# A change to a kernel

A Trainium2 kernel in Tile. Each change is traced through the code before it is run; then its result is given, and at the end why.

## The reference

~~~python
import numpy as np
import jax
import jax.numpy as jnp
def _softmax(x, axis=-1):
    return jax.nn.softmax(x, axis=axis)
def _gelu(x):
    return jax.nn.gelu(x, approximate=True)
def _silu(x):
    return jax.nn.silu(x)
def _sigmoid(x):
    return jax.nn.sigmoid(x)
def _layernorm(x, axis=-1, eps=1e-05):
    m = jnp.mean(x, axis=axis, keepdims=True)
    v = jnp.var(x, axis=axis, keepdims=True)
    return (x - m) / jnp.sqrt(v + eps)
def _scatter_add(tgt, idx, src, axis=0):
    return tgt.at[idx].add(src)
def _segment_sum(src, seg, n):
    return jax.ops.segment_sum(src, seg, n)
kernel_name = 'mk_seq_preln_d1_jaxref_r4_f49497'
def setup_inputs(seed: int=0):
    np.random.seed(seed)
    _w = jnp.asarray
    def _L0_attn_setup():
        import jax, jax.numpy as jnp
        import numpy as np
        D_MODEL = 512
        GN_EPS = 1e-05
        key = jax.random.key(seed)
        ks = jax.random.split(key, 6)
        B, T, D = (4, 512, D_MODEL)
        s = 1.0 / np.sqrt(D)
        return {'x': jax.random.normal(ks[0], (B, T, D), dtype=jnp.float32), 'Wr': jax.random.normal(ks[1], (D, D), dtype=jnp.float32) * s, 'Wk': jax.random.normal(ks[2], (D, D), dtype=jnp.float32) * s, 'Wv': jax.random.normal(ks[3], (D, D), dtype=jnp.float32) * s, 'Wo': jax.random.normal(ks[4], (D, D), dtype=jnp.float32) * s, 'decay': jnp.ones((D,), dtype=jnp.float32) * 0.99, 'gn_weight': jnp.ones((D,), dtype=jnp.float32), 'gn_bias': jnp.zeros((D,), dtype=jnp.float32)}
    _L0_attn_in = _L0_attn_setup()
    def _L0_ffn_setup():
        import jax, jax.numpy as jnp
        import numpy as np
        E = 64
        K = 4
        H = 512
        I = 384
        C = 64
        B, S = (1, 512)
        key = jax.random.key(seed)
        ks = jax.random.split(key, 8)
        sh = 1.0 / np.sqrt(H).astype(np.float32)
        si = 1.0 / np.sqrt(I).astype(np.float32)
        return {'x': jax.random.normal(ks[0], (B, S, H), jnp.float32), 'w_router': jax.random.normal(ks[1], (E, H), jnp.float32) * sh, 'w_gate': jax.random.normal(ks[2], (E, H, I), jnp.float32) * sh, 'w_up': jax.random.normal(ks[3], (E, H, I), jnp.float32) * sh, 'w_down': jax.random.normal(ks[4], (E, I, H), jnp.float32) * si, 'w_sh_gate': jax.random.normal(ks[5], (H, I), jnp.float32) * sh, 'w_sh_up': jax.random.normal(ks[6], (H, I), jnp.float32) * sh, 'w_sh_down': jax.random.normal(ks[7], (I, H), jnp.float32) * si}
    _L0_ffn_in = _L0_ffn_setup()
    _d = {'L0_attn_x': _L0_attn_in['x'], 'L0_attn_Wr': _L0_attn_in['Wr'], 'L0_attn_Wk': _L0_attn_in['Wk'], 'L0_attn_Wv': _L0_attn_in['Wv'], 'L0_attn_Wo': _L0_attn_in['Wo'], 'L0_attn_decay': _L0_attn_in['decay'], 'L0_attn_gn_weight': _L0_attn_in['gn_weight'], 'L0_attn_gn_bias': _L0_attn_in['gn_bias'], 'L0_ffn_w_router': _L0_ffn_in['w_router'], 'L0_ffn_w_gate': _L0_ffn_in['w_gate'], 'L0_ffn_w_up': _L0_ffn_in['w_up'], 'L0_ffn_w_down': _L0_ffn_in['w_down'], 'L0_ffn_w_sh_gate': _L0_ffn_in['w_sh_gate'], 'L0_ffn_w_sh_up': _L0_ffn_in['w_sh_up'], 'L0_ffn_w_sh_down': _L0_ffn_in['w_sh_down']}
    _x0 = _d['L0_attn_x']
    _d['L0_attn_x'] = jax.random.normal(jax.random.fold_in(jax.random.key(seed), 1), (2, 1024, 512), dtype=_x0.dtype)
    del _x0
    return _d
def reference(L0_attn_x, L0_attn_Wr, L0_attn_Wk, L0_attn_Wv, L0_attn_Wo, L0_attn_decay, L0_attn_gn_weight, L0_attn_gn_bias, L0_ffn_w_router, L0_ffn_w_gate, L0_ffn_w_up, L0_ffn_w_down, L0_ffn_w_sh_gate, L0_ffn_w_sh_up, L0_ffn_w_sh_down):
    def _L0_attn_ref(x, Wr, Wk, Wv, Wo, decay, gn_weight, gn_bias):
        import jax, jax.numpy as jnp
        import numpy as np
        D_MODEL = 512
        GN_EPS = 1e-05
        B, T, D = x.shape
        r = jax.nn.sigmoid(jnp.einsum('btd,ed->bte', x, Wr))
        k = jnp.einsum('btd,ed->bte', x, Wk)
        v = jnp.einsum('btd,ed->bte', x, Wv)
        d = jax.nn.sigmoid(decay)
        log_decay = jnp.log(jnp.clip(d, 1e-07, None))
        pos = jnp.arange(T, dtype=x.dtype)
        scale = jnp.exp(pos[:, None] * log_decay[None, :])
        scaled = k * v / jnp.clip(scale, 1e-10, None)[None]
        state = jnp.cumsum(scaled, axis=1) * scale[None]
        out = r * state
        mean = jnp.mean(out, axis=(1, 2), keepdims=True)
        var = jnp.mean(jnp.square(out - mean), axis=(1, 2), keepdims=True)
        normed = (out - mean) * jax.lax.rsqrt(var + GN_EPS)
        normed = normed * gn_weight + gn_bias
        return jnp.einsum('btd,ed->bte', normed, Wo)
    def _L0_ffn_ref(x, w_router, w_gate, w_up, w_down, w_sh_gate, w_sh_up, w_sh_down):
        import jax, jax.numpy as jnp
        import numpy as np
        E = 64
        K = 4
        H = 512
        I = 384
        C = 64
        B, S = (1, 512)
        b, s, h = x.shape
        xf = x.reshape(-1, h)
        T = xf.shape[0]
        P = T * K
        logits = xf @ w_router.T
        top_vals, top_idx = jax.lax.top_k(logits, K)
        w_tok = jax.nn.softmax(top_vals.astype(jnp.float32), axis=-1)
        e_flat = top_idx.reshape(-1)
        tok_flat = jnp.repeat(jnp.arange(T), K)
        w_flat = w_tok.reshape(-1)
        order = jnp.argsort(e_flat)
        tok_s = tok_flat[order]
        w_s = w_flat[order]
        counts = jnp.zeros((E,), jnp.int32).at[e_flat].add(1)
        offsets = jnp.cumsum(counts) - counts
        pos = offsets[:, None] + jnp.arange(C)[None, :]
        valid = jnp.arange(C)[None, :] < counts[:, None]
        pos_c = jnp.clip(pos, 0, P - 1)
        tok_ec = tok_s[pos_c]
        w_ec = jnp.where(valid, w_s[pos_c], 0.0)
        x_ec = xf[tok_ec]
        g = jax.nn.silu(jnp.einsum('ech,ehi->eci', x_ec, w_gate))
        u = jnp.einsum('ech,ehi->eci', x_ec, w_up)
        y = jnp.einsum('eci,eih->ech', g * u, w_down)
        contrib = (y * w_ec[..., None]).reshape(-1, h)
        combined = jnp.zeros_like(xf).at[tok_ec.reshape(-1)].add(contrib)
        sg = jax.nn.silu(xf @ w_sh_gate)
        su = xf @ w_sh_up
        combined = combined + sg * su @ w_sh_down
        return combined.reshape(b, s, h)
    x = L0_attn_x
    x = x + _L0_attn_ref(_layernorm(x, axis=-1), L0_attn_Wr, L0_attn_Wk, L0_attn_Wv, L0_attn_Wo, L0_attn_decay, L0_attn_gn_weight, L0_attn_gn_bias)
    x = x + _L0_ffn_ref(_layernorm(x, axis=-1), L0_ffn_w_router, L0_ffn_w_gate, L0_ffn_w_up, L0_ffn_w_down, L0_ffn_w_sh_gate, L0_ffn_w_sh_up, L0_ffn_w_sh_down)
    return x
_drawn_inputs = setup_inputs
def setup_inputs(seed=0):
    import zlib
    import numpy as np
    out = dict(_drawn_inputs(seed))
    spreads = {'L0_attn_decay': (0.9900000095367432, 0.2),
     'L0_attn_gn_weight': (1.0, 0.2),
     'L0_attn_gn_bias': (0.0, 0.1)}
    factors = {}
    for name, (base, spread) in spreads.items():
        noise = np.random.default_rng([zlib.crc32(name.encode()), seed]).standard_normal(out[name].shape)
        drawn = base * np.exp(spread * noise) if base else spread * noise
        out[name] = jnp.asarray(drawn.astype(out[name].dtype))
    for name, factor in factors.items():
        out[name] = (out[name] * factor).astype(out[name].dtype)
    return out
~~~

## The kernel

This version passes the check below.

~~~python
import math
from contextlib import ExitStack
import concourse.bass as bass
import concourse.tile as tile
from concourse import mybir
from concourse.masks import make_identity, make_upper_triangular
from concourse._compat import with_exitstack
F32 = mybir.dt.float32
F32R = mybir.dt.float32r
BF16 = mybir.dt.bfloat16
I32 = mybir.dt.int32
U32 = mybir.dt.uint32
AF = mybir.ActivationFunctionType
ALU = mybir.AluOpType
AX = mybir.AxisListType
PSUM = bass.MemoryType.PSUM
DRAM = bass.MemoryType.DRAM
LN_EPS = 1e-5
GN_EPS = 1e-5
SCALE_MIN = 1e-10
DECAY_MIN = 1e-7
LN2_HI = 0.693359375
LN2_LO = math.log(2.0) - LN2_HI
EXP_TERMS = 10
P = 128
B, T = 2, 1024
N, D, E, I = B * T, 512, 64, 384
K = 4
C = 64
KC = D // P
IC = I // P
G = 512
NT = N // P
NG = N // G
TG = G // P
GB = T // G
TB = T // P
SPARE = C
NW = KC * P
@with_exitstack
def preln_decay_attn_moe_kernel(
    ctx: ExitStack,
    tc: tile.TileContext,
    x: bass.AP,
    w_kvr: bass.AP,
    woT: bass.AP,
    decay: bass.AP,
    gn_w: bass.AP,
    gn_b: bass.AP,
    w_routerT: bass.AP,
    w_gate: bass.AP,
    w_up: bass.AP,
    w_down: bass.AP,
    w_sh_gate: bass.AP,
    w_sh_up: bass.AP,
    w_sh_down: bass.AP,
    out: bass.AP,
):
    nc = tc.nc
    const = ctx.enter_context(tc.tile_pool(name="const", bufs=1))
    small = ctx.enter_context(tc.tile_pool(name="small", bufs=3))
    dram = ctx.enter_context(tc.tile_pool(name="dram", bufs=1, space=DRAM))
    ps_tr = ctx.enter_context(tc.tile_pool(name="ps_tr", bufs=2, space=PSUM))
    ps_mm = ctx.enter_context(tc.tile_pool(name="ps_mm", bufs=5, space=PSUM))
    ps_tab = ctx.enter_context(tc.tile_pool(name="ps_tab", bufs=1, space=PSUM))
    acc = dram.tile([N + SPARE, D], F32, name="acc")
    xn_d = dram.tile([N + SPARE, D], F32, name="xn_d")
    def mm_tile(name):
        return ps_mm.tile([P, 512], F32, tag="mm", name=name)
    def tr_tile(name):
        return ps_tr.tile([P, 4, P], F32, tag="tr", name=name)
    ident = const.tile([P, P], F32, name="ident")
    make_identity(nc, ident)
    eps = const.tile([P, 1], F32, name="eps")
    nc.vector.memset(eps, LN_EPS)
    neg_half = const.tile([P, 1], F32, name="neg_half")
    nc.vector.memset(neg_half, -0.5)
    before = const.tile([P, P], BF16, name="before")
    ones_bf = const.tile([P, P], BF16, name="ones_bf")
    mean_mat = const.tile([P, P], F32, name="mean_mat")
    iota_e = const.tile([P, E], F32, name="iota_e")
    iota_c = const.tile([P, 2, C], F32, name="iota_c")
    tok_1 = const.tile([P, NT], F32, name="tok_1")
    spare_1 = const.tile([P, 1], F32, name="spare_1")
    w_rt = const.tile([P, KC, E], F32, name="w_rt")
    zero = const.tile([P, 1], F32, name="zero")
    nc.vector.memset(zero, 0.0)
    dec = const.tile([P, KC], F32, name="dec")
    gw = const.tile([P, KC], F32, name="gw")
    gb = const.tile([P, KC], F32, name="gb")
    dd = const.tile([P, KC], F32, name="dd")
    xn2T = {}
    xn2pool0 = ctx.enter_context(tc.tile_pool(name="xn2pool0", bufs=1))
    for g in range(GB):
        xn2T[g] = xn2pool0.tile([P, KC, G], F32, tag=f"xn2T_{g}", name=f"xn2T_{g}")
    def row_rstd(var, name):
        ve = small.tile([P, 1], F32, name=f"{name}_ve")
        nc.vector.tensor_scalar(ve, var, LN_EPS, None, ALU.add)
        rstd = small.tile([P, 1], F32, name=f"{name}_rstd")
        nc.gpsimd.tensor_tensor(rstd, ve, neg_half, ALU.pow)
        return rstd
    def row_stats(xt):
        st = small.tile([P, 6], F32, name="ln_st")
        nc.vector.bn_stats(st, xt)
        mv = small.tile([P, 2], F32, name="ln_mv")
        nc.vector.bn_aggr(mv, st)
        return mv[:, 0:1], row_rstd(mv[:, 1:2], "ln")
    def row_norm(xt, dst, mean, rstd):
        nmr = small.tile([P, 1], F32, name="ln_nmr")
        nc.vector.tensor_scalar(nmr, mean, rstd, -1.0, ALU.mult, ALU.mult)
        nc.scalar.activation(dst, xt, AF.Identity, bias=nmr, scale=rstd)
    def mm3(ps, lh, ll, rh, rl, first, last):
        nc.tensor.matmul(ps, lh, rh, start=first, stop=False)
        nc.tensor.matmul(ps, lh, rl, start=False, stop=False)
        nc.tensor.matmul(ps, ll, rh, start=False, stop=last)
    late = tc.alloc_tile_pool(name="late", bufs=1, side="right")
    lio = tc.alloc_tile_pool(name="lio", bufs=2, side="right")
    otp = tc.alloc_tile_pool(name="otp", bufs=10, side="right")
    aw = tc.alloc_tile_pool(name="aw", bufs=1)
    xin = tc.alloc_tile_pool(name="xin", bufs=3)
    xntp = tc.alloc_tile_pool(name="xntp", bufs=2)
    atmp = tc.alloc_tile_pool(name="atmp", bufs=2)
    xts = {}
    X2BUFS = 4
    def load_x(t):
        xt = xin.tile([P, D], F32, tag="x", name=f"x_{t}")
        nc.sync.dma_start(xt, x[t * P : (t + 1) * P, :])
        xts[t] = xt
    w_hl = [aw.tile([P, 2, 3, NW], F32R, tag=f"w_{c}", name=f"w_hl_{c}") for c in range(KC)]
    stages = {}
    def load_w(c):
        kv = otp.tile([P, 2, NW], F32, tag="oT", name=f"stage_kv_{c}")
        nc.sync.dma_start(kv, w_kvr[c, :, 0:2, :])
        r = otp.tile([P, NW], F32, tag="oT", name=f"stage_r_{c}")
        nc.sync.dma_start(r, w_kvr[c, :, 2, :])
        stages[c] = (kv, r)
    def split_w(c, lo_engine):
        kv, r = stages[c]
        nc.scalar.copy(w_hl[c][:, 0, 0:2, :], kv)
        lo_engine.tensor_tensor(w_hl[c][:, 1, 0:2, :], kv, w_hl[c][:, 0, 0:2, :].bitcast(F32), ALU.subtract)
        nc.scalar.copy(w_hl[c][:, 0, 2, :], r)
        lo_engine.tensor_tensor(w_hl[c][:, 1, 2, :], r, w_hl[c][:, 0, 2, :].bitcast(F32), ALU.subtract)
    load_x(0)
    load_x(1)
    load_x(2)
    load_w(0)
    load_x(3)
    nc.gpsimd.dma_start(dec, decay)
    nc.gpsimd.dma_start(gw, gn_w)
    nc.gpsimd.dma_start(gb, gn_b)
    xnTs = {}
    ln1 = {}
    def norm_stats(t):
        ln1[t] = row_stats(xts[t])
    def norm_apply(t):
        row_norm(xts[t], xts[t], *ln1.pop(t))
    def norm_turn(t):
        g, i = divmod(t, TG)
        if i == 0:
            xnTs[g] = xntp.tile([P, 2, KC, G], F32R, tag="xnT", name=f"xnT_{g}")
        xt = xts.pop(t)
        tr = tr_tile("tr_a")
        for c in range(KC):
            nc.tensor.transpose(tr[:, c, :], xt[:, c * P : (c + 1) * P], ident)
        cols = slice(i * P, (i + 1) * P)
        nc.scalar.copy(xnTs[g][:, 0, :, cols], tr)
        nc.vector.tensor_tensor(
            xnTs[g][:, 1, :, cols], tr, xnTs[g][:, 0, :, cols].bitcast(F32), ALU.subtract
        )
    for t in range(TG):
        norm_stats(t)
        if t > 0:
            norm_apply(t - 1)
            norm_turn(t - 1)
        if t == 0:
            split_w(0, nc.gpsimd)
        if t == 1:
            load_x(TG)
        if t == 2:
            load_x(TG + 1)
    norm_apply(TG - 1)
    norm_turn(TG - 1)
    z = small.tile([P, KC], F32, name="z")
    nc.vector.tensor_scalar(z, dec, -1.0, 80.0, ALU.mult, ALU.min)
    nc.vector.tensor_scalar(z, z, -80.0, None, ALU.max)
    n_i = small.tile([P, KC], I32, name="n_i")
    nc.vector.tensor_scalar(n_i, z, 1.0 / math.log(2.0), None, ALU.mult)
    n_f = small.tile([P, KC], F32, name="n_f")
    nc.vector.tensor_copy(n_f, n_i)
    f = small.tile([P, KC], F32, name="f")
    nc.vector.scalar_tensor_tensor(f, n_f, -LN2_HI, z, ALU.mult, ALU.add)
    nc.vector.scalar_tensor_tensor(f, n_f, -LN2_LO, f, ALU.mult, ALU.add)
    pow2 = small.tile([P, KC], I32, name="pow2")
    nc.vector.tensor_scalar(pow2, n_f, 127.0, float(1 << 23), ALU.add, ALU.mult)
    nc.vector.tensor_scalar(dd, f, 1.0 / math.factorial(EXP_TERMS), None, ALU.mult)
    for i in range(EXP_TERMS - 1, 0, -1):
        nc.vector.scalar_tensor_tensor(dd, dd, 1.0 / math.factorial(i), f, ALU.add, ALU.mult)
    nc.vector.scalar_tensor_tensor(dd, dd, 1.0, pow2.bitcast(F32), ALU.add, ALU.mult)
    nc.vector.tensor_scalar(dd, dd, 1.0, None, ALU.add)
    nc.vector.reciprocal(dd, dd)
    nc.vector.tensor_scalar(dd, dd, DECAY_MIN, None, ALU.max)
    before_f = otp.tile([P, P], F32, tag="oT", name="before_f")
    make_upper_triangular(nc, before_f, val=1.0, diag=False)
    nc.vector.tensor_copy(before, before_f)
    nc.vector.memset(ones_bf, 1.0)
    nc.vector.memset(mean_mat, 1.0 / P)
    nc.gpsimd.iota(
        iota_e, [[1, E]], base=0, channel_multiplier=0, allow_small_or_imprecise_dtypes=True
    )
    any_iota = dict(allow_small_or_imprecise_dtypes=True)
    nc.gpsimd.iota(iota_c, [[0, 2], [1, C]], base=0, channel_multiplier=0, **any_iota)
    nc.gpsimd.iota(tok_1, [[P, NT]], base=1, channel_multiplier=1, **any_iota)
    for h in range(2):
        nc.gpsimd.iota(spare_1[h * C : (h + 1) * C, :], [[0, 1]], base=N + 1, channel_multiplier=1, **any_iota)
    carry = late.tile([P, B, KC], F32, name="carry")
    w_end = late.tile([P, KC], F32, name="w_end")
    stats = [late.tile([P, GB, KC, 6], F32, name=f"st_{b}") for b in range(B)]
    outTs = {}
    def state_mm(g, c):
        xnT = xnTs[g]
        ps = {}
        for n, name in enumerate("kvr"):
            ps[name] = mm_tile(f"ps_{name}")
            for kc in range(KC):
                ws = slice(kc * P, (kc + 1) * P)
                mm3(
                    ps[name],
                    w_hl[c][:, 0, n, ws],
                    w_hl[c][:, 1, n, ws],
                    xnT[:, 0, kc, :],
                    xnT[:, 1, kc, :],
                    kc == 0,
                    kc == KC - 1,
                )
        return ps
    def state_rest(g, c, ps):
        b, h = divmod(g, GB)
        dcol = dd[:, c : c + 1].to_broadcast([P, G])
        kv = atmp.tile([P, G], F32, name="kv")
        if h == 0:
            nc.vector.memset(kv[:, 0:1], 1.0 / SCALE_MIN)
            nc.vector.tensor_tensor_scan(
                kv[:, 1:], dcol[:, 1:], zero.to_broadcast([P, G - 1]), kv[:, 0:1], ALU.mult, ALU.add
            )
            if b == 0:
                nc.vector.tensor_copy(w_end[:, c : c + 1], kv[:, G - 1 : G])
        else:
            nc.vector.tensor_tensor_scan(
                kv, dcol, zero.to_broadcast([P, G]), w_end[:, c : c + 1], ALU.mult, ALU.add
            )
        nc.vector.scalar_tensor_tensor(kv, kv, 1.0, ps["k"], ALU.min, ALU.mult)
        nc.vector.tensor_tensor(kv, kv, ps["v"], ALU.mult)
        r = atmp.tile([P, G], F32, name="r")
        nc.scalar.activation(r, ps["r"], AF.Sigmoid)
        nc.vector.tensor_tensor_scan(
            kv,
            dcol,
            kv,
            0.0 if h == 0 else carry[:, b, c : c + 1],
            ALU.mult,
            ALU.add,
        )
        if h < GB - 1:
            nc.vector.tensor_copy(carry[:, b, c : c + 1], kv[:, G - 1 : G])
        nc.gpsimd.tensor_tensor(r, r, kv, ALU.mult)
        nc.vector.bn_stats(stats[b][:, h, c, :], r)
        oT = otp.tile([P, 2, G], F32R, tag="oT", name=f"oT_{g}_{c}")
        nc.scalar.copy(oT[:, 0, :], r)
        nc.gpsimd.tensor_tensor(oT[:, 1, :], r, oT[:, 0, :].bitcast(F32), ALU.subtract)
        outTs[g, c] = oT
    wo_hl = late.tile([P, 2, KC, D], F32R, name="wo_hl")
    row_b = late.tile([P, D], F32, name="row_b")
    row_w = late.tile([P, D], F32, name="row_w")
    ones_r = late.tile([P, P], F32R, name="ones_r")
    ones_f = late.tile([P, P], F32, name="ones_f")
    nc.vector.memset(ones_f, 1.0)
    nc.vector.tensor_copy(ones_r, ones_f)
    def load_wo(c):
        st = otp.tile([P, 2, D], F32, tag="oT", name=f"stage_o_{c}")
        nc.sync.dma_start(st[:, 0, :], woT[c * P : (c + 1) * P, :])
        return st
    def prepare_wo(c, st):
        gbc = small.tile([P, P], F32, name="gbc", bufs=1)
        nc.vector.tensor_scalar(gbc, ones_f, gb[:, c : c + 1], None, ALU.mult)
        nc.vector.tensor_scalar(st[:, 1, :], st[:, 0, :], gw[:, c : c + 1], None, ALU.mult)
        nc.scalar.copy(wo_hl[:, 0, c, :], st[:, 1, :])
        nc.gpsimd.tensor_tensor(
            wo_hl[:, 1, c, :], st[:, 1, :], wo_hl[:, 0, c, :].bitcast(F32), ALU.subtract
        )
        pb = mm_tile("ps_rb")
        nc.tensor.matmul(pb, gbc, st[:, 0, :], start=True, stop=True)
        if c == 0:
            nc.scalar.copy(row_b, pb)
        else:
            nc.vector.tensor_tensor(row_b, row_b, pb, ALU.add)
    def sum_wo():
        pw = mm_tile("ps_rw")
        for c in range(KC):
            for h in range(2):
                nc.tensor.matmul(
                    pw,
                    ones_r,
                    wo_hl[:, h, c, :],
                    start=(c == 0 and h == 0),
                    stop=(c == KC - 1 and h == 1),
                )
        nc.scalar.copy(row_w, pw)
    gn = {}
    def group_norm(b):
        mv = small.tile([P, 2], F32, name="gn_mv")
        nc.vector.bn_aggr(mv, stats[b].rearrange("p h c s -> p (h c s)"))
        ps = mm_tile("ps_gn")
        nc.tensor.matmul(ps[:, 0:1], mean_mat, mv[:, 0:1], start=True, stop=True)
        nmean = small.tile([P, 1], F32, name="gn_nmean")
        nc.vector.tensor_scalar(nmean, ps[:, 0:1], -1.0, None, ALU.mult)
        dm = small.tile([P, 1], F32, name="gn_dm")
        nc.vector.tensor_tensor(dm, mv[:, 0:1], nmean, ALU.add)
        dev = small.tile([P, 1], F32, name="gn_dev")
        nc.vector.scalar_tensor_tensor(dev, dm, dm, mv[:, 1:2], ALU.mult, ALU.add)
        ps = mm_tile("ps_gn")
        nc.tensor.matmul(ps[:, 0:1], mean_mat, dev, start=True, stop=True)
        rstd = row_rstd(ps[:, 0:1], f"gn{b}")
        nmr = small.tile([P, 1], F32, name="gn_nmr")
        nc.vector.tensor_tensor(nmr, nmean, rstd, ALU.mult)
        row = late.tile([P, D], F32, name=f"gn_row", bufs=1)
        nc.vector.scalar_tensor_tensor(row, row_w, nmr, row_b, ALU.mult, ALU.add)
        gn[b] = (rstd, row)
    runs = {-1: None}
    table = ps_tab.tile([P, 512], F32, name="table")
    tiles = {}
    def out_load(t):
        xt = lio.tile([P, D], F32, tag="x2", name=f"x2_{t}", bufs=X2BUFS)
        nc.sync.dma_start(xt, x[t * P : (t + 1) * P, :])
        tiles[t] = dict(xt=xt)
    def out_mm(t):
        g, i = divmod(t, TG)
        cols = slice(i * P, (i + 1) * P)
        po = mm_tile("ps_o")
        for c in range(KC):
            mm3(
                po,
                outTs[g, c][:, 0, cols],
                outTs[g, c][:, 1, cols],
                wo_hl[:, 0, c, :],
                wo_hl[:, 1, c, :],
                c == 0,
                c == KC - 1,
            )
        tiles[t]["po"] = po
    def out_stats(t):
        q = tiles[t]
        rstd, row = gn[t // TB]
        xt = q["xt"]
        nc.gpsimd.tensor_tensor(xt, xt, row, ALU.add)
        nc.vector.scalar_tensor_tensor(xt, q["po"], rstd, xt, ALU.mult, ALU.add)
        nc.sync.dma_start(out[t * P : (t + 1) * P, :], xt)
        q["ln"] = row_stats(xt)
    def out_norm(t):
        q = tiles[t]
        xn = lio.tile([P, D], F32, tag="xn", name=f"xn_{t}")
        row_norm(q["xt"], xn, *q["ln"])
        nc.sync.dma_start(xn_d[t * P : (t + 1) * P, :], xn)
        q["xn"] = xn
    def out_turn(t):
        q = tiles[t]
        g, i = divmod(t, TG)
        tr = tr_tile("tr_b")
        for c in range(KC):
            nc.tensor.transpose(tr[:, c, :], q["xn"][:, c * P : (c + 1) * P], ident)
        q["xT"] = xn2T[g][:, :, i * P : (i + 1) * P]
        nc.scalar.copy(q["xT"], tr)
    def route_top(t):
        q = tiles[t]
        pl = mm_tile("ps_l")
        for c in range(KC):
            nc.tensor.matmul(
                pl[:, :E], q["xT"][:, c, :], w_rt[:, c, :], start=(c == 0), stop=(c == KC - 1)
            )
        top = small.tile([P, 8], F32, name="top")
        nc.vector.max(top, pl[:, :E])
        idx = small.tile([P, 8], U32, name="idx")
        nc.vector.max_index(idx, top, pl[:, :E])
        idx_f = small.tile([P, K], F32, name="idx_f")
        nc.vector.tensor_copy(idx_f, idx[:, :K])
        hot = small.tile([P, K, E], BF16, name="hot")
        nc.vector.tensor_tensor(
            hot,
            iota_e.unsqueeze(1).to_broadcast([P, K, E]),
            idx_f.unsqueeze(2).to_broadcast([P, K, E]),
            ALU.is_equal,
        )
        mask = small.tile([P, E], BF16, name="mask")
        with nc.allow_low_precision(reason="sums of ones, at most K"):
            nc.vector.tensor_reduce(mask, hot.rearrange("p k e -> p e k"), AX.X, ALU.add)
        zt = small.tile([P, K], F32, name="sm_z")
        nc.vector.tensor_scalar(zt, top[:, :K], top[:, 0:1], None, ALU.subtract)
        s = small.tile([P, K], F32, name="sm_s")
        nc.scalar.activation(s, zt, AF.Sigmoid)
        if t < NT - 1:
            if t == 0:
                runs[t] = mask
            else:
                runs[t] = small.tile([P, E], BF16, name="run")
                nc.vector.tensor_tensor(runs[t], runs[t - 1], mask, ALU.add)
        q.update(hot=hot, mask=mask, s=s)
    def route_slots(t):
        q = tiles.pop(t)
        hot, s = q["hot"], q["s"]
        pr = mm_tile("ps_rank")
        nc.tensor.matmul(pr[:, :E], before, q["mask"], start=True, stop=(t == 0))
        if t > 0:
            nc.tensor.matmul(pr[:, :E], ones_bf, runs[t - 1], start=False, stop=True)
        w = small.tile([P, K], F32, name="sm_q")
        nc.vector.tensor_scalar(w, s, -1.0, 1.0, ALU.mult, ALU.add)
        nc.vector.reciprocal(w, w)
        nc.vector.tensor_tensor(w, s, w, ALU.mult)
        tot = small.tile([P, 1], F32, name="sm_tot")
        nc.vector.tensor_reduce(tot, w, AX.X, ALU.add)
        nc.vector.reciprocal(tot, tot)
        vals = small.tile([P, K, 3], F32R, name="vals")
        nc.vector.tensor_copy(vals[:, :, 0], tok_1[:, t : t + 1].to_broadcast([P, K]))
        nc.vector.tensor_scalar(w, w, tot, None, ALU.mult)
        nc.vector.tensor_copy(vals[:, :, 1], w)
        nc.vector.tensor_tensor(vals[:, :, 2], w, vals[:, :, 1].bitcast(F32), ALU.subtract)
        entry = lio.tile([P, K, 3, E], F32R, name="entry")
        nc.gpsimd.tensor_tensor(
            entry,
            hot.unsqueeze(2).to_broadcast([P, K, 3, E]),
            vals.bitcast(F32).unsqueeze(3).to_broadcast([P, K, 3, E]),
            ALU.mult,
        )
        places = small.tile([P, K, E], F32, name="places", bufs=1)
        nc.vector.tensor_tensor(places, hot, pr[:, :E].unsqueeze(1).to_broadcast([P, K, E]), ALU.mult)
        rank = small.tile([P, K], F32, name="rank")
        nc.vector.tensor_reduce(rank, places, AX.X, ALU.add)
        at_rank = lio.tile([P, K, P], F32R, name="at_rank")
        nc.vector.tensor_tensor(
            at_rank,
            iota_c.rearrange("p h c -> p (h c)").unsqueeze(1).to_broadcast([P, K, P]),
            rank.unsqueeze(2).to_broadcast([P, K, P]),
            ALU.is_equal,
        )
        for k in range(K):
            nc.tensor.matmul(
                table[:, : 3 * E],
                at_rank[:, k, :],
                entry[:, k].rearrange("p v e -> p (v e)"),
                start=(t == 0 and k == 0),
                stop=(t == NT - 1 and k == K - 1),
            )
    zrow = otp.tile([P, D], F32, tag="oT", name="zrow")
    nc.gpsimd.memset(zrow, 0.0)
    for dst in (xn_d, out, acc):
        nc.sync.dma_start(dst[N : N + SPARE, :], zrow[:SPARE, :])
    for t in range(NT):
        nc.sync.dma_start(acc[t * P : (t + 1) * P, :], zrow)
    nc.sync.dma_start(w_rt, w_routerT.rearrange("(c p) e -> p c e", p=P))
    out_at = {}
    STEPS = NG * KC
    for t, step in enumerate((8, 8, 9, 9, 10, 11, 12, 13)):
        out_at[t] = step
    at = {}
    for t, step in out_at.items():
        for lag, fn in ((-1, out_load), (0, out_mm), (1, out_norm), (1, out_turn), (2, route_top), (3, route_slots)):
            at.setdefault(step + lag, []).append((lag, t, fn))
    stage_o = {}
    for s_ in range(STEPS):
        g, c = divmod(s_, KC)
        if s_ + 1 < KC:
            load_w(s_ + 1)
        if s_ + 6 < NT and s_ + 6 > TG:
            load_x(s_ + 6)
        if TG <= s_ + 5 < NT:
            norm_stats(s_ + 5)
            norm_apply(s_ + 5)
        if 3 <= s_ < 3 + KC:
            stage_o[s_ - 3] = load_wo(s_ - 3)
        ps = state_mm(g, c)
        now = sorted(at.get(s_, []), key=lambda q: (-q[0], q[1]))
        for lag, t, fn in now:
            if lag > 0:
                fn(t)
        if TG <= s_ + 4 < NT:
            norm_turn(s_ + 4)
        if s_ + 1 < KC:
            split_w(s_ + 1, nc.gpsimd)
        for lag, t, fn in now:
            if lag == 0:
                fn(t)
        state_rest(g, c, ps)
        if 4 <= s_ < 4 + KC:
            prepare_wo(s_ - 4, stage_o.pop(s_ - 4))
        if s_ == 8:
            sum_wo()
            group_norm(0)
        for lag, t, fn in now:
            if lag == 0:
                out_stats(t)
        for lag, t, fn in now:
            if lag < 0:
                fn(t)
        if s_ == STEPS - 1:
            for t in range(TB, TB + 3):
                out_load(t)
    atmp.release()
    xntp.release()
    xin.release()
    aw.release()
    keep = ctx.enter_context(tc.tile_pool(name="keep", bufs=1, reuse_waits="tile"))
    for g in range(GB, NG):
        xn2T[g] = keep.tile([P, KC, G], F32, tag=f"xn2T_{g}", name=f"xn2T_{g}")
    NBUF = 11
    ew = ctx.enter_context(tc.tile_pool(name="ew", bufs=NBUF, reuse_waits="tile"))
    SHW = KC * I
    loaded = {}
    IN_FLIGHT = 3
    flights = []
    def paced(dma):
        flights.append(dma.ins)
        if len(flights) > IN_FLIGHT:
            tc.add_manual_dep(
                dma.ins,
                flights[-1 - IN_FLIGHT].name,
                mybir.DependencyInfo(mybir.DependencyClass.Sync, mybir.DependencyReason.DATA),
                reason="pace",
            )
    def load(n, e):
        src, ch = ((w_gate, KC), (w_up, KC), (w_down, IC))[n]
        w = ew.tile([P, SHW], F32, tag="w", name=f"w{n}_{e}")
        paced(nc.sync.dma_start(w, src[e].rearrange("(p c) i -> p (c i)", c=ch)))
        loaded[n, e] = w.rearrange("p (c i) -> p c i", c=ch)
    NP = E // 2
    order = []
    for j in range(NP + 1):
        for n, jj in ((0, j), (1, j), (2, j - 1)):
            if 0 <= jj < NP:
                order += [(n, jj), (n, jj + NP)]
    n_loaded = 0
    def load_to(n):
        nonlocal n_loaded
        while n_loaded < min(n, len(order)):
            load(*order[n_loaded])
            n_loaded += 1
    load_to(NBUF)
    LAGS = ((out_mm, 0), (out_stats, 0), (out_norm, 1), (out_turn, 2), (route_top, 3), (route_slots, 4))
    for step in sorted(k for k in at if k >= STEPS):
        for lag, t, fn in at[step]:
            fn(t)
    for u in range(TB, NT + LAGS[-1][1]):
        if u + 3 < NT:
            out_load(u + 3)
        for fn, lag in (LAGS[0], *LAGS[:2:-1], LAGS[1], LAGS[2]):
            if TB <= u - lag < NT:
                fn(u - lag)
            if u == TB and fn is out_mm:
                group_norm(1)
    otp.release()
    lio.release()
    late.release()
    shw = tc.alloc_tile_pool(name="shw", bufs=1, side="right", reuse_waits="tile")
    sht = tc.alloc_tile_pool(name="sht", bufs=1, side="right", reuse_waits="tile")
    etmp = tc.alloc_tile_pool(name="etmp", bufs=2, side="right", reuse_waits="tile")
    wsh = [shw.tile([P, 2, SHW], F32R, name=f"wsh_{n}") for n in range(3)]
    def load_shared():
        for n, (src, ch) in enumerate(((w_sh_gate, KC), (w_sh_up, KC), (w_sh_down, IC))):
            st = ew.tile([P, SHW], F32, tag="w", name=f"stage_sh_{n}")
            paced(nc.sync.dma_start(st.rearrange("p (c i) -> p c i", c=ch), src.rearrange("(c p) i -> p c i", p=P)))
            nc.scalar.copy(wsh[n][:, 0, :], st)
            nc.vector.tensor_tensor(wsh[n][:, 1, :], st, wsh[n][:, 0, :].bitcast(F32), ALU.subtract)
    tok_s = const.tile([P, E], U32, name="tok_s")
    tok_g = const.tile([P, E // 2], U32, name="tok_g")
    w_g = const.tile([P, E // 2], F32, name="w_g")
    free = small.tile([P, E], F32, name="free")
    nc.vector.tensor_scalar(free, table[:, :E], 0.0, spare_1, ALU.is_equal, ALU.mult)
    nc.vector.scalar_tensor_tensor(tok_s, table[:, :E], -1.0, free, ALU.add, ALU.add)
    w_hi = small.tile([P, E], F32, name="w_hi")
    nc.vector.tensor_copy(w_hi, table[:, E : 2 * E])
    for h in range(2):
        rows, es = slice(h * C, (h + 1) * C), slice(h * (E // 2), (h + 1) * (E // 2))
        nc.vector.tensor_copy(tok_g[rows, :], tok_s[rows, es])
        nc.vector.tensor_tensor(
            w_g[rows, :], table[rows, 2 * E + h * (E // 2) : 2 * E + (h + 1) * (E // 2)], w_hi[rows, es], ALU.add
        )
    xhl = {}
    def shared_split(g):
        xhl[g] = sht.tile([P, 2, KC, G], F32R, tag="xhl", name=f"xhl_{g}")
        nc.scalar.copy(xhl[g][:, 0], xn2T[g])
        nc.vector.tensor_tensor(xhl[g][:, 1], xn2T[g], xhl[g][:, 0].bitcast(F32), ALU.subtract)
    def shared_hidden(g, ic, hT):
        pg, pu = mm_tile("ps_sg"), mm_tile("ps_su")
        for n, ps in ((0, pg), (1, pu)):
            for c in range(KC):
                cs = slice(c * I + ic * P, c * I + (ic + 1) * P)
                mm3(
                    ps,
                    wsh[n][:, 0, cs],
                    wsh[n][:, 1, cs],
                    xhl[g][:, 0, c, :],
                    xhl[g][:, 1, c, :],
                    c == 0,
                    c == KC - 1,
                )
        sg = etmp.tile([P, G], F32, name="sg", bufs=1)
        nc.scalar.activation(sg, pg, AF.Sigmoid)
        nc.vector.tensor_tensor(sg, sg, pg, ALU.mult)
        nc.vector.tensor_tensor(sg, sg, pu, ALU.mult)
        nc.scalar.copy(hT[:, 0, ic, :], sg)
        nc.vector.tensor_tensor(hT[:, 1, ic, :], sg, hT[:, 0, ic, :].bitcast(F32), ALU.subtract)
    def shared_down(g, i, hT):
        po = mm_tile("ps_so")
        cols = slice(i * P, (i + 1) * P)
        for ic in range(IC):
            ds = slice(ic * D, (ic + 1) * D)
            mm3(
                po,
                hT[:, 0, ic, cols],
                hT[:, 1, ic, cols],
                wsh[2][:, 0, ds],
                wsh[2][:, 1, ds],
                ic == 0,
                ic == IC - 1,
            )
        ysh = etmp.tile([P, D], F32, tag="y", name="ysh", bufs=3)
        nc.scalar.copy(ysh, po)
        t = g * TG + i
        dst = acc if t % 2 == 1 and t < NT - 2 else out
        nc.gpsimd.dma_start(dst[t * P : (t + 1) * P, :], ysh, accum_op=ALU.add)
    def shared_units():
        for g in range(NG):
            hT = sht.tile([P, 2, IC, G], F32R, tag="sh_hT", name=f"sh_hT_{g}")
            shared_split(g)
            for ic in range(IC):
                yield shared_hidden(g, ic, hT)
            for i in range(TG):
                yield shared_down(g, i, hT)
    def gather_pair(j):
        xg = etmp.tile([P, D], F32, tag="xg", name=f"xg_{j}", bufs=3)
        nc.gpsimd.indirect_dma_start(
            out=xg,
            out_offset=None,
            in_=xn_d,
            in_offset=bass.IndirectOffsetOnAxis(ap=tok_g[:, j : j + 1], axis=0),
        )
        return xg
    pairs = {}
    def pair_turn(j):
        tr = tr_tile("tr_x")
        xg = xgs.pop(j)
        for c in range(KC):
            nc.tensor.transpose(tr[:, c, :], xg[:, c:D:KC], ident)
        xgT = etmp.tile([P, KC, P], F32, name="xgT")
        nc.vector.tensor_copy(xgT, tr)
        pairs[j] = dict(xgT=xgT)
    def pair_in(j, k):
        q = pairs[j]
        q[k] = mm_tile(f"ps_{k}")
        for c in range(KC):
            for h in range(2):
                half = slice(h * C, (h + 1) * C)
                nc.tensor.matmul(
                    q[k][half, :I],
                    q["xgT"][:, c, half],
                    loaded[k, j + h * NP][:, c, :],
                    start=(c == 0),
                    stop=(c == KC - 1),
                )
    def pair_act(j):
        q = pairs[j]
        hg = etmp.tile([P, I], F32, name="hg")
        nc.scalar.activation(hg, q[0][:, :I], AF.Sigmoid)
        nc.vector.tensor_tensor(hg, hg, q[0][:, :I], ALU.mult)
        nc.vector.tensor_tensor(hg, hg, q[1][:, :I], ALU.mult)
        q["hg"] = hg
    def pair_turn_h(j):
        q = pairs[j]
        tr = tr_tile("tr_h")
        for c in range(IC):
            nc.tensor.transpose(tr[:, c, :], q["hg"][:, c:I:IC], ident)
        hT = etmp.tile([P, IC, P], F32, name="hT")
        nc.scalar.copy(hT, tr[:, :IC, :])
        q["hT"] = hT
    def pair_out(j):
        q = pairs.pop(j)
        py = mm_tile("ps_y")
        for c in range(IC):
            for h in range(2):
                half = slice(h * C, (h + 1) * C)
                nc.tensor.matmul(
                    py[half, :],
                    q["hT"][:, c, half],
                    loaded[2, j + h * NP][:, c, :],
                    start=(c == 0),
                    stop=(c == IC - 1),
                )
        y = etmp.tile([P, D], F32, tag="y", name="y", bufs=3)
        nc.scalar.activation(y, py, AF.Copy, scale=w_g[:, j : j + 1])
        for h in range(2):
            nc.gpsimd.indirect_dma_start(
                out=acc if h == 1 and j < MERGE else out,
                out_offset=bass.IndirectOffsetOnAxis(ap=tok_s[:C, j + h * NP : j + h * NP + 1], axis=0),
                in_=y[h * C : (h + 1) * C, :],
                in_offset=None,
                compute_op=ALU.add,
            )
    units = shared_units()
    MERGE = NP - 2
    FIRST = 4
    xgs = {}
    for j in range(2):
        xgs[j] = gather_pair(j)
    pair_turn(0)
    used = 0
    for j in range(NP + 1):
        if j + 2 < NP:
            xgs[j + 2] = gather_pair(j + 2)
        for k in range(2):
            if j < NP:
                pair_in(j, k)
                used += 2
                load_to(used + NBUF)
        if j < NP:
            pair_act(j)
        if j + 1 < NP:
            pair_turn(j + 1)
        if j >= FIRST:
            next(units, None)
        if j > 0:
            pair_out(j - 1)
            if j == MERGE:
                for g in range(NG):
                    rows = slice(g * G, (g + 1) * G)
                    dst, src = (m[rows, :].rearrange("(p a) d -> p (a d)", p=P) for m in (out, acc))
                    nc.gpsimd.dma_start(dst, src, accum_op=ALU.add, max_dma_last_dim=2048)
            used += 2
            load_to(used + NBUF)
        if j < NP:
            pair_turn_h(j)
        if j == 1:
            load_shared()
    for _ in units:
        pass
    etmp.release()
    sht.release()
    shw.release()
def kernel(**inputs):
    import numpy as np
    import concourse.bacc as bacc
    from concourse.bass_utils import run_bass_kernel_spmd
    def get(name):
        return np.asarray(inputs[name])
    def by_partition(v):
        return v.reshape(-1, 128).T
    def by_chunk(w):
        return w.reshape(KC, P, KC, P).transpose(0, 3, 2, 1)
    x = get("L0_attn_x")
    arrays = {
        "x": x.reshape(-1, x.shape[-1]),
        "w_kvr": np.stack([by_chunk(get(f"L0_attn_W{n}")) for n in "kvr"], axis=2).reshape(KC, P, 3, KC * P),
        "woT": get("L0_attn_Wo").T,
        "decay": by_partition(get("L0_attn_decay")),
        "gn_w": by_partition(get("L0_attn_gn_weight")),
        "gn_b": by_partition(get("L0_attn_gn_bias")),
        "w_routerT": get("L0_ffn_w_router").T,
        "w_gate": get("L0_ffn_w_gate"),
        "w_up": get("L0_ffn_w_up"),
        "w_down": get("L0_ffn_w_down"),
        "w_sh_gate": get("L0_ffn_w_sh_gate"),
        "w_sh_up": get("L0_ffn_w_sh_up"),
        "w_sh_down": get("L0_ffn_w_sh_down"),
    }
    nc = bacc.Bacc("TRN2", target_bir_lowering=False, num_devices=1)
    feed, args = {}, {}
    for name, a in arrays.items():
        a = np.ascontiguousarray(a)
        feed[f"in_{name}"] = a
        args[name] = nc.dram_tensor(
            f"in_{name}", a.shape, mybir.dt.from_np(a.dtype), kind="ExternalInput"
        ).ap()
    args["out"] = nc.dram_tensor("out_0", (N + SPARE, D), F32, kind="ExternalOutput").ap()
    with tile.TileContext(nc) as tc:
        preln_decay_attn_moe_kernel(tc, **args)
    r = run_bass_kernel_spmd(nc, [feed], core_ids=[0])
    return r.results[0]["out_0"][:N].reshape(x.shape)
~~~

## The check

Each version is built for the chip and then run in the instruction-level simulator with its race detector on. The run must end, and the outputs must be finite and agree with the reference within bounds. A version can fail by a data race, a semaphore race, a deadlock, NaN or inf, wrong values, a read of memory that it has not written, or a refusal by the build. The simulator fills memory that was never written with NaN and refuses most reads of bytes that still belong to an earlier tile. Tile gives a tile its slot at its first write; tiles of one tag take their slots in the order in which the code first writes them, while other ready work may be reordered; a deadlock over slots is found when the kernel is built. The race detector takes semaphore waits and drains, with what follows from them, as order. Queue order serves between TensorE's matmuls and transposes, except in the row-tile case below; on another engine it does not order a compute instruction's write after an earlier compute instruction's read, whatever the distance. It also counts as data races, when nothing orders them, two engines on one PSUM bank and 32-partition quadrant, reads included; two matmuls from different row tiles of one tiling mode into one bank and quadrant; and two Pool instructions in which different Q7 cores both read or both write the same 16 partitions, the cores being counted from each operand's start partition. A wait on an engine's compute instruction covers its earlier compute instructions. Most reads of SBUF or PSUM bytes last written under another tensor's name are refused, padding included.

## Change 1, to the kernel above

~~~diff
--- before.py
+++ after.py
@@ -448,12 +448,13 @@
                 start=(t == 0 and k == 0),
                 stop=(t == NT - 1 and k == K - 1),
             )
-    zrow = otp.tile([P, D], F32, tag="oT", name="zrow")
-    nc.gpsimd.memset(zrow, 0.0)
-    for dst in (xn_d, out, acc):
-        nc.sync.dma_start(dst[N : N + SPARE, :], zrow[:SPARE, :])
-    for t in range(NT):
-        nc.sync.dma_start(acc[t * P : (t + 1) * P, :], zrow)
+    def clear():
+        zrow = otp.tile([P, D], F32, tag="oT", name="zrow")
+        nc.gpsimd.memset(zrow, 0.0)
+        for dst in (xn_d, out, acc):
+            nc.sync.dma_start(dst[N : N + SPARE, :], zrow[:SPARE, :])
+        for t in range(NT):
+            nc.sync.dma_start(acc[t * P : (t + 1) * P, :], zrow)
     nc.sync.dma_start(w_rt, w_routerT.rearrange("(c p) e -> p c e", p=P))
     out_at = {}
     STEPS = NG * KC
@@ -490,6 +491,8 @@
         state_rest(g, c, ps)
         if 4 <= s_ < 4 + KC:
             prepare_wo(s_ - 4, stage_o.pop(s_ - 4))
+        if s_ == 6:
+            clear()
         if s_ == 8:
             sum_wo()
             group_norm(0)
@@ -606,6 +609,7 @@
         nc.vector.tensor_tensor(sg, sg, pu, ALU.mult)
         nc.scalar.copy(hT[:, 0, ic, :], sg)
         nc.vector.tensor_tensor(hT[:, 1, ic, :], sg, hT[:, 0, ic, :].bitcast(F32), ALU.subtract)
+    merged = []
     def shared_down(g, i, hT):
         po = mm_tile("ps_so")
         cols = slice(i * P, (i + 1) * P)
@@ -623,7 +627,7 @@
         ysh = etmp.tile([P, D], F32, tag="y", name="ysh", bufs=3)
         nc.scalar.copy(ysh, po)
         t = g * TG + i
-        dst = acc if t % 2 == 1 and t < NT - 2 else out
+        dst = acc if t % 2 == 1 and not merged else out
         nc.gpsimd.dma_start(dst[t * P : (t + 1) * P, :], ysh, accum_op=ALU.add)
     def shared_units():
         for g in range(NG):
@@ -703,7 +707,7 @@
                 compute_op=ALU.add,
             )
     units = shared_units()
-    MERGE = NP - 2
+    MERGE = NP - 5
     FIRST = 4
     xgs = {}
     for j in range(2):
@@ -727,6 +731,7 @@
         if j > 0:
             pair_out(j - 1)
             if j == MERGE:
+                merged.append(j)
                 for g in range(NG):
                     rows = slice(g * G, (g + 1) * G)
                     dst, src = (m[rows, :].rearrange("(p a) d -> p (a d)", p=P) for m in (out, acc))
~~~

### Trace

1. The diff, hunk by hunk.
- Hunk 1: the `zrow` memset and its zeroing DMAs (spare rows of `xn_d`, `out`, `acc`; all rows of `acc`) move into `clear()`. Touches pool `otp`, tag "oT", bufs=10.
- Hunk 2: `clear()` is called at `s_ == 6`, after `prepare_wo(2)`.
- Hunk 3: new list `merged`.
- Hunk 4: `shared_down` sends odd tiles to `acc` only while `merged` is empty.
- Hunk 5: `MERGE` goes from 30 to 27; it steers `pair_out` and the merge DMA.
- Hunk 6: `merged.append(j)` just before the merge DMAs.

2. Slots of tag "oT", steps 0 to 6. A stage pair is freed by `split_w`, `stage_o_c` by `prepare_wo(c)`, `oT_g_c` by the last `out_mm` of group g.
- Write order: kv0, r0, before_f; step 0: kv1, r1, oT00; step 1: kv2, r2, oT01; step 2: kv3, r3, oT02; step 3: so0, oT03; step 4: so1, oT10; step 5: so2, oT11; step 6: so3, oT12, then zrow.
- When zrow is written, the long-lived tiles are oT00 to oT03 and oT10 to oT12, 7 in all. so3 lives until `prepare_wo(3)` at step 7, which makes 8. so2 is on its way out after `prepare_wo(2)`, 9 at worst.
- zrow is therefore at most the tenth tile and gets a slot without depending on later work.

3. Slots, steps 7 to 9. Can a later oT wait on something that waits on it?
- Step 7: oT13 joins 7 oT tiles, so3 and zrow, 10 in all. so2 must be gone, and its release needs only step 6 work.
- Step 8: `out_mm(0)`, `out_mm(1)`, then oT20. The tiles oT00 to oT13 hold 8; so3 goes after `prepare_wo(3)`. oT20 is the ninth or tenth.
- Step 9: `out_mm(2)` and `out_mm(3)` are written before `state_rest`. They free oT00 to oT03, and oT21 then has room.
- zrow's release needs 19 DMAs on `nc.sync`. Each depends only on the memset and on first writes to DRAM rows. None needs an oT slot.
- Sync-queue neighbours ahead of them are `load_x(12)` and `load_wo(3)`. They wait on an `xin` slot (freed by `norm_turn` of earlier tiles) and an "oT" slot (7 tiles live at that point). Neither needs zrow.
- From step 10 the count is group 1's four tiles plus group 2's. At step 12, oT30 makes 4+4+1 = 9. At step 13 `out_mm(7)` precedes oT31 and frees group 1. These later counts do not include zrow, so no cycle over slots forms.

4. Who writes the zeroed rows before their first read?
- Spare rows of `xn_d` are read by `gather_pair`, after routing, long after step 6.
- Spare rows of `out` and `acc` are first touched by `pair_out` with `compute_op=ALU.add`.
- `acc` rows 0 to N are first read by the accumulating DMAs of the expert loop.
- The first `out_stats` write to `out` is at step 8, on rows below N, disjoint from the spare rows.
- `clear()` runs once, because `s_` takes the value 6 once in `range(16)`. All these rows are written earlier in the code than their readers, and Tile records the RAW edges on these tensors.

5. The memset's GpSimd neighbours. Before it stands the subtract into `wo_hl[:, 1, 2, :]`, after it `tensor_tensor(r, r, kv)` of step 7. All operands start at partition 0 over 128 partitions, so each Q7 core keeps its own 16 partitions. The tiles differ. The slot's earlier occupant is released after all its accessors before zrow is first written.

6. The shared units by loop index. `next(units)` runs for j = 4 to 32, giving unit u = j − 4. Each group has 3 hidden units and 4 down units, 28 in all.
- Group 0 down units are u = 3..6, t = 0..3, j = 7..10. Group 1: t = 4..7, j = 14..17. Group 2: t = 8..11, j = 21..24.
- Group 3 hidden units are u = 21..23, j = 25..27. Its down units are u = 24..27, so t = 12, 13, 14, 15 at j = 28, 29, 30, 31.
- `yield shared_down(...)` evaluates the call during `next`, so `merged` is read at that j.
- Check against the old constant: with MERGE = 30, t = 13 at j = 29 came before the merge and t = 15 at j = 31 after it. That matches `t < NT - 2`.

7. Does anything land in `acc` after the new merge at j = 27?
- At j = 27 the order is `next(units)` (hidden unit 23, no DRAM write), `pair_out(26)`, `merged.append(27)`, merge.
- `pair_out(26)`: h = 1 and 26 < 27, so it goes to `acc`, before the merge in the code.
- `pair_out(27)` at j = 28: 27 < 27 is false, so it goes to `out`. Pairs 28 to 31 do the same.
- `shared_down` for t = 13 at j = 29 and t = 15 at j = 31: `not merged` is false, so both go to `out`. Under the old condition t = 13 would have gone to `acc` after the merge and been lost; hunk 4 closes that.
- Odd tiles 1 to 11 go to `acc` at j ≤ 24, ahead of the merge.
- `j == MERGE` holds once, so `acc` is added once. Its four slices of G rows cover rows 0 to 2047.

8. Ordering of accumulating DMAs on `out`. The Trainium skill, "DMA: Bandwidth & Descriptors", states that an accumulate beside another access of the same bytes loses data unless it waits for the earlier DMA's semaphore. It also states that a shared queue gives no order.
- New neighbours are the merge at j = 27, then `shared_down(12)` and both scatters of `pair_out(27)` into `out`; later, t = 13 goes into `out`.
- The indirect scatters name the whole `out` AP as destination, so they overlap every row slice in the access history. Tile draws WAW edges between them and the merge or shared DMAs, and it generates the semaphores.
- The merge slice g = 3 (rows 1536 to 2047) overlaps t = 12..15 directly, which gives a tracked edge.
- The merge's read of `acc` follows the scatter of `pair_out(26)`, whose destination AP is all of `acc`.
- Indices within one scatter are still one expert's 64 slots, with distinct spare rows for empty ones.

9. Build matters. No tile shape, dtype or engine changes. zrow `[P, D]` fp32 is 2 KiB per partition, below the tag's 4 KiB maximum. PSUM use is untouched. The longer chain of `out` DMAs waits on `y` and `ysh` slots (bufs=3), whose releases wait for earlier DMAs into `out` and `acc`. `MERGE` is defined before the first `pair_out` call, and `merged` before `shared_units` runs.

10. Weighing. No certain fault was found. The tightest new point is the "oT" pool reaching 10 tiles at step 7, relieved by releases that need no later slot. The riskiest new access is `shared_down` for t = 13 after the earlier merge, closed by `dst = acc if t % 2 == 1 and not merged else out` together with `merged.append(j)`. A residual chance remains of a slot deadlock from reordering around the sync queue. The forecast is that the version passes.

Verdict before the run: it passes the check (chance of passing: 88 in 100).

### Result

The version passed the check.

## Why change 1 passed

A near version gave wrong values:

~~~text
output 0 (2, 1024, 512): relative error 9.453e-02 (under 2e-2 is asked for); farthest at (1, 732, 478): 0.43564191460609436 for -2.5285253524780273
~~~

From that version to this one:

~~~diff
--- before.py
+++ after.py
@@ -610,4 +610,5 @@
         nc.scalar.copy(hT[:, 0, ic, :], sg)
         nc.vector.tensor_tensor(hT[:, 1, ic, :], sg, hT[:, 0, ic, :].bitcast(F32), ALU.subtract)
+    merged = []
     def shared_down(g, i, hT):
         po = mm_tile("ps_so")
@@ -627,5 +628,5 @@
         nc.scalar.copy(ysh, po)
         t = g * TG + i
-        dst = acc if t % 2 == 1 and t < NT - 2 else out
+        dst = acc if t % 2 == 1 and not merged else out
         nc.gpsimd.dma_start(dst[t * P : (t + 1) * P, :], ysh, accum_op=ALU.add)
     def shared_units():
@@ -731,4 +732,5 @@
             pair_out(j - 1)
             if j == MERGE:
+                merged.append(j)
                 for g in range(NG):
                     rows = slice(g * G, (g + 1) * G)
~~~

The fragile place is the choice of `dst` in `shared_down`. The rule comes from the code: `acc` is added into `out` once, at `j == MERGE`, so anything accumulated into `acc` later is lost.

`next(units, None)` starts at j = 4, with seven units per group, so tiles 12 to 15 are written at j = 28 to 31. In the original kernel `MERGE = NP - 2` is 30, so tile 13 reached `acc` at j = 29, before the merge. That protected `t < NT - 2` there.

With `MERGE = NP - 5`, which is 27, tile 13 comes after the merge. `merged.append(j)` fills the list at j = 27, and `dst = acc if t % 2 == 1 and not merged else out` then sends tiles 13 and 15 to `out`. In `pair_out`, `j < MERGE` keeps the scatters right: pair 26 is the last into `acc` and precedes the merge.

The near version kept `t < NT - 2`, so tile 13, rows 1664 to 1791, lost its shared-expert term. Its farthest element (1, 732, 478) is row 1024 + 732 = 1756, inside that tile.

The moved `zrow` also fits: tag "oT" holds at most 10 tiles at `s_` = 7, against `bufs=10`. The chip was not run.

The trace in hindsight. Steps 6 and 7 decided it: they placed tile 13 at j = 29, after the merge at 27, and named the closing line.

Step 5 is false in "after it `tensor_tensor(r, r, kv)` of step 7". The next GpSimd instruction in the code is `nc.gpsimd.tensor_tensor(rstd, ve, neg_half, ALU.pow)`, reached through `norm_stats(12)` at `s_` = 7. It uses other tiles from partition 0, so the finding stands.

Steps 4 and 8 rested on Tile tracking DRAM accesses, the indirect scatters included, which no printed line shows; the race detector reported nothing. The build settles step 10's doubt about a slot deadlock: none was found.

To carry over. When a one-time merge of a side accumulator moves earlier in a loop, work out the loop index of every write into that accumulator, and check that each condition written with a constant still sends the later writes to the final output.
